# A change to a kernel

A Trainium2 kernel in Tile. Each change is traced through the code before it is run; then its result is given, and at the end why.

## The inputs

From the reference program:

~~~python
kernel_name = 'mk_conv_preact_d4_conv_nhwc192_a7f274'
~~~

The reference program's inputs, by name, type and shape:

~~~text
x: float32 [4, 64, 64, 192]
L0_conv_in_proj_w: float32 [4, 768, 192]
L0_conv_conv_w: float32 [4, 384, 4]
L0_conv_conv_b: float32 [4, 384]
L0_conv_x_proj_w: float32 [4, 44, 384]
L0_conv_dt_proj_w: float32 [4, 384, 12]
L0_conv_dt_proj_b: float32 [4, 384]
L0_conv_A_log: float32 [4, 384, 16]
L0_conv_D_skip: float32 [4, 384]
L0_conv_out_proj_w: float32 [4, 192, 384]
L0_conv_fc_w: float32 [192, 768]
L0_conv_fc_b: float32 [192]
L1_conv_in_proj_w: float32 [768, 192]
L1_conv_conv_w: float32 [384, 1, 3, 3]
L1_conv_conv_b: float32 [384]
L1_conv_x_proj_w: float32 [44, 384]
L1_conv_dt_w: float32 [384, 12]
L1_conv_dt_b: float32 [384]
L1_conv_A_logs: float32 [384, 16]
L1_conv_Ds: float32 [384]
L1_conv_ln_w: float32 [384]
L1_conv_ln_b: float32 [384]
L1_conv_out_proj_w: float32 [192, 384]
L2_conv_in_proj_w: float32 [192, 384]
L2_conv_conv_w: float32 [192, 1, 3, 3]
L2_conv_conv_b: float32 [192]
L2_conv_x_proj_w: float32 [4, 192, 44]
L2_conv_dt_w: float32 [4, 12, 192]
L2_conv_dt_b: float32 [4, 192]
L2_conv_A_logs: float32 [4, 192, 16]
L2_conv_Ds: float32 [4, 192]
L2_conv_ln_g: float32 [192]
L2_conv_ln_b: float32 [192]
L2_conv_out_w: float32 [192, 192]
L3_conv_in_proj_w: float32 [768, 192]
L3_conv_conv_w: float32 [384, 1, 3, 3]
L3_conv_conv_b: float32 [384]
L3_conv_x_proj_weight: float32 [4, 44, 384]
L3_conv_dt_projs_weight: float32 [4, 384, 12]
L3_conv_dt_projs_bias: float32 [4, 384]
L3_conv_A_logs: float32 [1536, 16]
L3_conv_Ds: float32 [1536]
L3_conv_ln_gamma: float32 [384]
L3_conv_ln_beta: float32 [384]
L3_conv_out_proj_w: float32 [192, 384]
~~~

## The kernel

This version passes the check below.

~~~python
from contextlib import ExitStack, contextmanager
import concourse.bass as bass
import concourse.tile as tile
from concourse import mybir
from concourse.masks import make_identity
F32 = mybir.dt.float32
AF = mybir.ActivationFunctionType
ALU = mybir.AluOpType
AX = mybir.AxisListType
PSUM = bass.MemoryType.PSUM
DRAM = bass.MemoryType.DRAM
NLE = "natural_log_exp_and_others"
NB, C, H, W = 4, 192, 64, 64
L = H * W
HP = 96
T = 512
NCH = L // T
R = T // W
NS = 16
DR = 12
NG = 4
NT = 2
POOL_SHORT = 2, 7
POOL_LONG = 1, 3
GN_EPS = 1e-5
LN_EPS = 1e-5
def img(ap):
    return ap.rearrange("p (h w) -> p h w", w=W)
def rows(ap):
    return ap.rearrange("p (r w) -> p r w", w=W)
class Net:
    def __init__(self, tc, d, const):
        self.tc, self.nc, self.d = tc, tc.nc, d
        self.pinned = {}
        nc = self.nc
        self.ident = const.tile([128, 128], F32, tag="ident", name="ident")
        make_identity(nc, self.ident)
        self.gmat = const.tile([HP, HP], F32, tag="gmat", name="gmat")
        nc.sync.dma_start(self.gmat, d["gmat"])
        self.mean_w = {}
        for p, n in ((128, 384), (96, 192)):
            m = const.tile([p, p], F32, tag=f"mean{n}", name=f"mean{n}")
            nc.vector.memset(m, 1.0 / n)
            self.mean_w[n] = m
    @contextmanager
    def behind(self, instructions):
        with ExitStack() as stack:
            for i in instructions:
                stack.enter_context(self.tc.issue_after(i.ins))
            yield
    def load_x(self, pool, x_src, key):
        x = pool.tile([HP, 2, L], F32, tag="x", name=f"x_{key}")
        for q in range(4):
            s = slice(q * (L // 4), (q + 1) * (L // 4))
            self.nc.sync.dma_start(x[:, :, s], x_src[:, :, s])
        return x
    def rsqrt(self, pool, out, v, shape, key):
        nc = self.nc
        t = pool.tile(shape, F32, tag="rsq", name=f"rsq_{key}")
        nc.scalar.activation(t, v, AF.Ln)
        nc.scalar.activation(out, t, AF.Exp, scale=-0.5)
        nc.vector.tensor_tensor(t, out, out, ALU.mult)
        nc.vector.tensor_tensor(t, t, v, ALU.mult)
        nc.vector.tensor_scalar(t, t, -0.5, 1.5, ALU.mult, ALU.add)
        nc.vector.tensor_tensor(out, out, t, ALU.mult)
    def stats(self, keep, pool, pp, x, key):
        nc = self.nc
        sums = pool.tile([HP, 2], F32, tag="sums", name=f"sums_{key}")
        nc.vector.tensor_reduce(sums, x, AX.X, ALU.add)
        ps = pp.tile([HP, 2], F32, tag="gps", bufs=1, name=f"gm_{key}")
        nc.tensor.matmul(ps, self.gmat, sums, start=True, stop=True)
        mean = keep.tile([HP, 2], F32, tag="mean", name=f"mean_{key}")
        nc.vector.tensor_copy(mean, ps)
        neg = pool.tile([HP, 2], F32, tag="neg", name=f"neg_{key}")
        nc.vector.tensor_scalar(neg, mean, -1.0, None, ALU.mult)
        part = pool.tile([HP, 2, 4], F32, tag="part", name=f"part_{key}")
        for k in range(2):
            for q in range(4):
                n = L // 4
                junk = pool.tile([HP, n], F32, tag="junk", bufs=2, name=f"junk_{key}{k}{q}")
                nc.scalar.activation(
                    junk, x[:, k, q * n : (q + 1) * n], AF.Square, bias=neg[:, k : k + 1],
                    accum_out=part[:, k, q : q + 1],
                )
        sq = pool.tile([HP, 2], F32, tag="sums", name=f"sq_{key}")
        nc.vector.tensor_reduce(sq, part, AX.X, ALU.add)
        ps = pp.tile([HP, 2], F32, tag="gps", bufs=1, name=f"gv_{key}")
        nc.tensor.matmul(ps, self.gmat, sq, start=True, stop=True)
        v = pool.tile([HP, 2], F32, tag="gvar", name=f"v_{key}")
        nc.vector.tensor_scalar(v, ps, GN_EPS, None, ALU.add)
        rstd = keep.tile([HP, 2], F32, tag="rstd", name=f"rstd_{key}")
        self.rsqrt(pool, rstd, v, [HP, 2], f"g{key}")
        return mean, rstd
    def normalize(self, out, x, norm):
        mean, rstd = norm
        for k in range(2):
            self.nc.vector.tensor_scalar(
                out[:, k], x[:, k], mean[:, k : k + 1], rstd[:, k : k + 1],
                ALU.subtract, ALU.mult,
            )
    def conv(self, pool, pp, xn, xc, sums, P, nb, w_u, cpack, taps, shape, interior, borders, snake, key):
        nc = self.nc
        k = len(taps)
        r0, c0 = interior
        wu = pool.tile([HP, 2, nb * P], F32, tag="wu", name=f"wu_{key}")
        nc.sync.dma_start(wu, w_u)
        cp = pool.tile([P, nb, cpack.shape[-1]], F32, tag="cp", name=f"cp_{key}")
        nc.sync.dma_start(cp, cpack)
        def silu(o, v, b):
            bias = cp[:, b, k : k + 1]
            if not snake:
                return nc.scalar.activation(o, v, AF.Silu, bias=bias)
            nc.scalar.activation(o[:, 0::2, :], v[:, 0::2, :], AF.Silu, bias=bias)
            return nc.scalar.activation(o[:, 1::2, ::-1], v[:, 1::2, :], AF.Silu, bias=bias)
        done = []
        for b in [*range(1, nb), 0]:
            pad = pool.tile([P, *shape], F32, tag="pad", bufs=nb, name=f"pad_{key}{b}")
            for sl in borders:
                nc.gpsimd.memset(pad[(slice(None), *sl)], 0.0)
            for ch in range(NCH):
                pu = pp.tile([P, T], F32, tag="pu", bufs=4, name=f"pu_{key}{b}{ch}")
                for h in range(2):
                    nc.tensor.matmul(
                        pu, wu[:, h, b * P : (b + 1) * P], xn[:, h, ch * T : (ch + 1) * T],
                        start=h == 0, stop=h == 1,
                    )
                nc.scalar.copy(pad[:, r0 + ch * R : r0 + (ch + 1) * R, c0 : c0 + W], rows(pu))
            if b:
                acc = img(sums[:, b, :])
                for i, (tr, tcol) in enumerate(taps):
                    v = pad[:, tr : tr + H, tcol : tcol + W]
                    if i == 0:
                        nc.vector.tensor_scalar(acc, v, cp[:, b, :1], None, ALU.mult)
                    else:
                        nc.vector.scalar_tensor_tensor(
                            acc, v, cp[:, b, i : i + 1], acc, ALU.mult, ALU.add
                        )
                done.append(silu(img(xc[:, b, :]), acc, b))
                continue
            diag = pool.tile([P, k, P], F32, tag="diag", name=f"dg_{key}")
            nc.vector.tensor_tensor(
                diag,
                self.ident[:P, None, :P].to_broadcast([P, k, P]),
                cp[:, b, :k, None].to_broadcast([P, k, P]),
                ALU.mult,
            )
            for ch in range(NCH):
                pc = pp.tile([P, T], F32, tag="pc", bufs=3, name=f"pc_{key}{ch}")
                for i, (tr, tcol) in enumerate(taps):
                    nc.tensor.matmul(
                        pc, diag[:, i, :],
                        pad[:, tr + ch * R : tr + (ch + 1) * R, tcol : tcol + W],
                        start=i == 0, stop=i == k - 1,
                    )
                done.append(silu(rows(xc[:, b, ch * T : (ch + 1) * T]), rows(pc), b))
        return done
    def conv1d(self, pool, pp, xn, xc, sums, w_u, cpack, cols, rev, key):
        taps = [6 - k if rev else k for k in range(4)]
        if cols:
            return self.conv(
                pool, pp, xn, xc, sums, 128, 3, w_u, cpack, [(t, 0) for t in taps], (H + 6, W), (3, 0),
                [(slice(0, 3),), (slice(H + 3, H + 6),)], False, key,
            )
        return self.conv(
            pool, pp, xn, xc, sums, 128, 3, w_u, cpack, [(0, t) for t in taps], (H, W + 6), (0, 3),
            [(slice(None), slice(0, 3)), (slice(None), slice(W + 3, W + 6))], False, key,
        )
    def conv2d(self, pool, pp, xn, xc, sums, P, nb, w_u, cpack, snake, key):
        return self.conv(
            pool, pp, xn, xc, sums, P, nb, w_u, cpack, [(i, j) for i in range(3) for j in range(3)],
            (H + 2, W + 2), (1, 1),
            [(slice(0, 1),), (slice(H + 1, H + 2),),
             (slice(1, H + 1), slice(0, 1)), (slice(1, H + 1), slice(W + 1, W + 2))],
            snake, key,
        )
    def keep(self, ins):
        engine = ins.ins.engine
        prev = self.pinned.get(engine)
        if prev is not None:
            self.tc.add_manual_dep(
                ins.ins, prev.name,
                mybir.DependencyInfo(mybir.DependencyClass.NoSync, mybir.DependencyReason.DATA),
                reason="program order",
            )
        self.pinned[engine] = ins.ins
        return ins
    def scans(self, sp, pp, dp, xc, y, P, nb, dirs, short, snake):
        nc, keep = self.nc, self.keep
        zeros = None
        if short:
            zeros = sp.tile([P, NT, R], F32, tag="zeros", bufs=1, name=f"zeros_{dirs[0][3]}")
            keep(nc.vector.memset(zeros, 0.0))
        def view(t, b, ci, cols):
            if cols:
                return img(t[:, b, :])[:, :, ci * R : (ci + 1) * R].rearrange("p h w -> p w h")
            return rows(t[:, b, ci * T : (ci + 1) * T])
        class Direction:
            pass
        def direction(i):
            w, cols, rev, key = dirs[i]
            o = Direction()
            o.cols, o.rev, o.key, o.first = cols, rev, key, i == 0
            o.xw = sp.tile([P, nb, DR + 2 * NS], F32, tag="xw", bufs=2, name=f"xw_{key}")
            keep(nc.sync.dma_start(o.xw, w["x"]))
            o.dtw = sp.tile([DR, nb * P], F32, tag="dtw", bufs=2, name=f"dtw_{key}")
            keep(nc.sync.dma_start(o.dtw, w["dt"]))
            o.vec = vec = sp.tile([P, nb, 2 + NS], F32, tag="vec", bufs=2, name=f"vec_{key}")
            keep(nc.sync.dma_start(vec, w["vec"]))
            if w.get("twice"):
                keep(nc.vector.tensor_tensor(vec[:, :, 0:1], vec[:, :, 0:1], vec[:, :, 0:1], ALU.add))
            o.A = sp.tile([P, nb, NS], F32, tag="A", bufs=2, name=f"A_{key}")
            keep(nc.scalar.activation(o.A, vec[:, :, 2:], AF.Exp))
            keep(nc.vector.tensor_scalar(o.A, o.A, -1.0, None, ALU.mult))
            o.dgD = sp.tile([P, nb, P], F32, tag="dgD", bufs=2, name=f"dgD_{key}")
            keep(nc.gpsimd.tensor_tensor(
                o.dgD,
                self.ident[:P, None, :P].to_broadcast([P, nb, P]),
                vec[:, :, 1:2].to_broadcast([P, nb, P]),
                ALU.mult,
            ))
            if not short:
                o.carry = sp.tile([P, nb, NS], F32, tag="carry", bufs=2, name=f"carry_{key}")
                keep(nc.gpsimd.memset(o.carry, 0.0))
            return o
        class Chunk:
            pass
        chunks = []
        for i in range(len(dirs)):
            for ci in range(NCH)[:: -1 if dirs[i][2] else 1]:
                c = Chunk()
                c.i, c.ci, c.key = i, ci, f"{dirs[i][3]}{ci}"
                chunks.append(c)
        def p_dir(c):
            prev = chunks[c.n - 1].o if c.n else None
            c.o = prev if prev and chunks[c.n - 1].i == c.i else direction(c.i)
            c.B, c.C, c.py = {}, {}, {}
        def p_px(c):
            c.px = pp.tile([DR + 2 * NS, T], F32, tag="pxd", bufs=1, name=f"px_{c.key}")
            for b in range(nb):
                keep(nc.tensor.matmul(
                    c.px, c.o.xw[:, b, :], view(xc, b, c.ci, c.o.cols), start=b == 0, stop=b == nb - 1
                ))
        def p_dbl(c):
            c.dbl = sp.tile([DR + 2 * NS, T], F32, tag="dbl", bufs=2, name=f"dbl_{c.key}")
            keep(nc.scalar.copy(c.dbl, c.px))
            c.bc = dp.tile([2 * NS, T], F32, tag="bc", bufs=3, name=f"bc_{c.key}")
            keep(nc.sync.dma_start(c.bc, c.dbl[DR:, :]))
            c.delta = sp.tile([P, nb, T], F32, tag="delta", bufs=2, name=f"delta_{c.key}")
        def p_pd(b):
            def f(c):
                c.pd = pp.tile([P, T], F32, tag="pxd", bufs=1, name=f"pd_{c.key}{b}")
                keep(nc.tensor.matmul(
                    c.pd, c.o.dtw[:, b * P : (b + 1) * P], c.dbl[:DR, :], start=True, stop=True
                ))
            return f
        def p_pre(b):
            def f(c):
                keep(nc.scalar.activation(c.delta[:, b, :], c.pd, AF.Identity, bias=c.o.vec[:, b, 0:1]))
            return f
        def p_softplus(c):
            keep(nc.scalar.activation(c.delta, c.delta, AF.Softplus))
        def p_du(c):
            c.du = sp.tile([P, nb, T], F32, tag="du", bufs=2, name=f"du_{c.key}")
            x = xc.rearrange("p b (h w) -> p b h w", w=W)
            if c.o.cols:
                x = x[:, :, :, c.ci * R : (c.ci + 1) * R].rearrange("p b h w -> p b w h")
            else:
                x = x[:, :, c.ci * R : (c.ci + 1) * R, :]
            du, delta = (v.rearrange("p b (r w) -> p b r w", w=W) for v in (c.du, c.delta))
            keep(nc.gpsimd.tensor_tensor(du, delta, x, ALU.mult))
        prepare = [p_dir, p_px, p_dbl]
        for b in range(nb):
            prepare += [p_pd(b), p_pre(b)]
        prepare += [p_softplus, p_du]
        def load(c, g):
            s = g * NG
            c.B[g] = sp.tile([P, NG, T], F32, tag="B", bufs=2, name=f"B_{c.key}_{g}")
            keep(nc.sync.dma_start(c.B[g], c.bc[s : s + NG, :].partition_broadcast(P)))
            c.C[g] = sp.tile([P, NG, T], F32, tag="C", bufs=2, name=f"C_{c.key}_{g}")
            keep(nc.sync.dma_start(c.C[g], c.bc[NS + s : NS + s + NG, :].partition_broadcast(P)))
        class Tile:
            pass
        per_chunk = NS // NT * nb
        share = POOL_SHORT if short else POOL_LONG
        tiles = []
        for n, c in enumerate(chunks):
            c.n = n
            for j in range(NS // NT):
                for b in range(nb):
                    t = Tile()
                    t.c, t.b, t.j, t.n0 = c, b, j, j * NT
                    t.g, t.half = t.n0 // NG, j % (NG // NT)
                    k = len(tiles)
                    t.pool_c = (k + 1) * share[0] // share[1] > k * share[0] // share[1]
                    t.key = f"{c.key}_{t.n0}{b}"
                    tiles.append(t)
        def decay(t):
            c, o = t.c, t.c.o
            t.dA = pp.tile([P, NT, T], F32, tag="dA", bufs=2, name=f"dA_{t.key}")
            for n in range(NT):
                k = t.n0 + n
                keep(nc.scalar.activation(
                    t.dA[:, n, :], c.delta[:, t.b, :], AF.Exp, scale=o.A[:, t.b, k : k + 1]
                ))
            if short:
                starts = t.dA.rearrange("p n (s w) -> p n s w", w=W)[:, :, :, W - 1 if o.rev else 0]
                keep(nc.scalar.copy(starts, zeros))
        def inflow(t):
            s = t.half * NT
            t.u = sp.tile([P, NT, T], F32, tag="u", bufs=3, name=f"u_{t.key}")
            keep(nc.gpsimd.tensor_tensor(
                t.u, t.c.du[:, t.b, None, :].to_broadcast([P, NT, T]),
                t.c.B[t.g][:, s : s + NT, :], ALU.mult,
            ))
        def scan(t):
            o = t.c.o
            t.h = t.dA
            if t.pool_c:
                t.h = sp.tile([P, NT, T], F32, tag="h", bufs=2, name=f"h_{t.key}")
            if short:
                af, uf, hf = (x.rearrange("p n t -> p (n t)") for x in (t.dA, t.u, t.h))
                if o.rev:
                    af, uf, hf = af[:, ::-1], uf[:, ::-1], hf[:, ::-1]
                keep(nc.vector.tensor_tensor_scan(hf, af, uf, 0.0, ALU.mult, ALU.add))
                return
            for n in range(NT):
                af, uf, hf = t.dA[:, n, :], t.u[:, n, :], t.h[:, n, :]
                if o.rev:
                    af, uf, hf = af[:, ::-1], uf[:, ::-1], hf[:, ::-1]
                k = t.n0 + n
                keep(nc.vector.tensor_tensor_scan(
                    hf, af, uf, o.carry[:, t.b, k : k + 1], ALU.mult, ALU.add
                ))
        def save_carry(t):
            o = t.c.o
            keep(nc.scalar.copy(
                o.carry[:, t.b, t.n0 : t.n0 + NT], t.h[:, :, 0 if o.rev else T - 1]
            ))
        def outflow(t, engine):
            s = t.half * NT
            t.cm = sp.tile([P, NT, T], F32, tag="c", bufs=3, name=f"c_{t.key}")
            keep(engine.tensor_tensor(t.cm, t.h, t.c.C[t.g][:, s : s + NT, :], ALU.mult))
        def total(t):
            c, b = t.c, t.b
            if t.j == 0:
                py = pp.tile([P, T], F32, tag=f"py{b}", bufs=1, name=f"py_{c.key}_{b}")
                c.py[b] = py
                keep(nc.tensor.matmul(
                    py, c.o.dgD[:, b, :], view(xc, b, c.ci, c.o.cols), start=True, stop=False
                ))
                if not c.o.first:
                    keep(nc.tensor.matmul(
                        py, self.ident[:P, :P], view(y, b, c.ci, c.o.cols), start=False, stop=False
                    ))
            for n in range(NT):
                keep(nc.tensor.matmul(
                    c.py[b], self.ident[:P, :P], t.cm[:, n, :], start=False, stop=t.n0 + n == NS - 1
                ))
        def store(t):
            c = t.c
            o, ps = view(y, t.b, c.ci, c.o.cols), rows(c.py[t.b])
            if snake:
                keep(nc.scalar.copy(o[:, 0::2, :], ps[:, 0::2, :]))
                keep(nc.scalar.copy(o[:, 1::2, ::-1], ps[:, 1::2, :]))
            else:
                keep(nc.scalar.copy(o, ps))
        first = chunks[0]
        for f in prepare:
            f(first)
        load(first, 0)
        at = {2 + (per_chunk - 7) * i // (len(prepare) - 1): f for i, f in enumerate(prepare)}
        assert len(at) == len(prepare)
        N = len(tiles)
        decay(tiles[0])
        inflow(tiles[0])
        inflow(tiles[1])
        late = None
        for s in range(N + 1):
            t = tiles[s] if s < N else None
            if s + 1 < N:
                decay(tiles[s + 1])
            if t:
                scan(t)
            if s + 4 < N and tiles[s + 4].b == 0 and tiles[s + 4].half == 0:
                load(tiles[s + 4].c, tiles[s + 4].g)
            if s + 2 < N:
                inflow(tiles[s + 2])
            if s and tiles[s - 1].pool_c:
                outflow(tiles[s - 1], nc.gpsimd)
            if t and not t.pool_c:
                outflow(t, nc.vector)
            if t and not short:
                save_carry(t)
            if s:
                total(tiles[s - 1])
                if tiles[s - 1].j == NS // NT - 1:
                    store(tiles[s - 1])
            if t and t.c.n + 1 < len(chunks):
                f = at.get(s - t.c.n * per_chunk)
                if f:
                    f(chunks[t.c.n + 1])
    def layernorm(self, pool, pp, y, P, nb, gamma, key):
        nc = self.nc
        ones = self.mean_w[P * nb]
        for ch in range(NCH):
            s = slice(ch * T, (ch + 1) * T)
            k = f"{key}{ch}"
            pm = pp.tile([P, T], F32, tag="pm", bufs=2, name=f"pm_{k}")
            for b in range(nb):
                nc.tensor.matmul(pm, ones, y[:, b, s], start=b == 0, stop=b == nb - 1)
            sq = pool.tile([P, nb, T], F32, tag="sq", bufs=2, name=f"sq_{k}")
            for b in range(nb):
                nc.vector.tensor_tensor(y[:, b, s], y[:, b, s], pm, ALU.subtract)
                nc.scalar.activation(sq[:, b, :], y[:, b, s], AF.Square)
            pv = pp.tile([P, T], F32, tag="pv", bufs=2, name=f"pv_{k}")
            for b in range(nb):
                nc.tensor.matmul(pv, ones, sq[:, b, :], start=b == 0, stop=b == nb - 1)
            v = pool.tile([P, T], F32, tag="v", bufs=2, name=f"v_{k}")
            nc.vector.tensor_scalar(v, pv, LN_EPS, None, ALU.add)
            r = pool.tile([P, T], F32, tag="r", bufs=2, name=f"r_{k}")
            self.rsqrt(pool, r, v, [P, T], k)
            for b in range(nb):
                nc.vector.scalar_tensor_tensor(
                    y[:, b, s], y[:, b, s], gamma[:, b, :], r, ALU.mult, ALU.mult
                )
    def gate_out(self, pool, pp, y, P, nb, wz, wo, beta, x_src, norm, acc_src, bias, dst, key):
        nc = self.nc
        for ch in range(NCH):
            s = slice(ch * T, (ch + 1) * T)
            k = f"{key}{ch}"
            x = pool.tile([HP, 2, T], F32, tag="gx", bufs=3, name=f"gx_{k}")
            nc.sync.dma_start(x, x_src[:, :, s])
            acc = x
            if acc_src is not x_src:
                acc = pool.tile([HP, 2, T], F32, tag="ga", bufs=3, name=f"ga_{k}")
                nc.sync.dma_start(acc, acc_src[:, :, s])
            xn = pool.tile([HP, 2, T], F32, tag="gn", bufs=2, name=f"gn_{k}")
            self.normalize(xn, x, norm)
            o = pool.tile([P, nb, T], F32, tag="go", bufs=2, name=f"go_{k}")
            for b in range(nb):
                pz = pp.tile([P, T], F32, tag="pz", bufs=3, name=f"pz_{k}{b}")
                for h in range(2):
                    nc.tensor.matmul(
                        pz, wz[:, h, b * P : (b + 1) * P], xn[:, h, :], start=h == 0, stop=h == 1
                    )
                z = pool.tile([P, T], F32, tag="gz", bufs=3, name=f"gz_{k}{b}")
                nc.scalar.activation(z, pz, AF.Silu)
                if beta is None:
                    nc.vector.tensor_tensor(o[:, b, :], y[:, b, s], z, ALU.mult)
                else:
                    nc.vector.scalar_tensor_tensor(
                        o[:, b, :], y[:, b, s], beta[:, b, :], z, ALU.add, ALU.mult
                    )
            res = pool.tile([HP, 2, T], F32, tag="gr", bufs=3, name=f"gr_{k}")
            for h in range(2):
                po = pp.tile([HP, T], F32, tag="po", bufs=2, name=f"po_{k}{h}")
                for b in range(nb):
                    nc.tensor.matmul(
                        po, wo[:, b, h * HP : (h + 1) * HP], o[:, b, :],
                        start=b == 0, stop=b == nb - 1,
                    )
                if bias is None:
                    nc.vector.tensor_tensor(res[:, h, :], po, acc[:, h, :], ALU.add)
                else:
                    nc.vector.scalar_tensor_tensor(
                        res[:, h, :], po, bias[:, h, :], acc[:, h, :], ALU.add, ALU.add
                    )
            nc.sync.dma_start(dst[:, :, s], res)
    def layer0(self, x_src, dst, dp):
        tc, nc, d = self.tc, self.nc, self.d
        P, nb = 128, 3
        with tc.tile_pool(name="a_keep", bufs=1) as keep:
            norm = None
            for i in range(4):
                key = f"a{i}"
                cols, rev = i >= 2, i % 2 == 1
                xc = keep.tile([P, nb, L], F32, tag="xc", name=f"xc_{key}")
                y = keep.tile([P, nb, L], F32, tag="y", name=f"y_{key}")
                with tc.tile_pool(name=f"{key}_p1", bufs=1) as pool, tc.tile_pool(
                    name=f"{key}_p1ps", bufs=1, space=PSUM
                ) as pp:
                    x = self.load_x(pool, x_src, key)
                    if norm is None:
                        nc.scalar.preload_act_table_set(NLE)
                        norm = self.stats(keep, pool, pp, x, key)
                    self.normalize(x, x, norm)
                    silu = self.conv1d(
                        pool, pp, x, xc, y,
                        d["a_in"][i].rearrange("(k p) m -> p k m", p=HP)[:, :, :384],
                        d["a_conv"][i].rearrange("(b p) k -> p b k", p=P),
                        cols, rev, key,
                    )
                with tc.tile_pool(name=f"{key}_p2", bufs=1) as sp, tc.tile_pool(
                    name=f"{key}_p2ps", bufs=1, space=PSUM
                ) as pp:
                    with self.behind(silu):
                        self.keep(nc.scalar.preload_act_table_set(NLE))
                    w = {
                        "x": d["a_x"][i].rearrange("(b p) k -> p b k", p=P),
                        "dt": d["a_dt"][i],
                        "vec": d["a_vec"][i].rearrange("(b p) k -> p b k", p=P),
                    }
                    self.scans(sp, pp, dp, xc, y, P, nb, [(w, cols, rev, key)], True, False)
                with tc.tile_pool(name=f"{key}_p3", bufs=1) as pool, tc.tile_pool(
                    name=f"{key}_p3ps", bufs=1, space=PSUM
                ) as pp:
                    wz = pool.tile([HP, 2, 384], F32, tag="wz", name=f"wz_{key}")
                    nc.sync.dma_start(
                        wz, d["a_in"][i].rearrange("(k p) m -> p k m", p=HP)[:, :, 384:]
                    )
                    ow = pool.tile([HP, 2, 384], F32, tag="ow", name=f"ow_{key}")
                    nc.sync.dma_start(ow, d["a_out"][i].rearrange("(k p) m -> p k m", p=HP))
                    part = (i + 2) % 4 * C
                    fw = pool.tile([HP, 2, C], F32, tag="fw", name=f"fw_{key}")
                    nc.sync.dma_start(
                        fw, d["a_fc"][part : part + C, :].rearrange("(k p) m -> p k m", p=HP)
                    )
                    wo = pool.tile([P, nb, C], F32, tag="wo", name=f"wo_{key}")
                    for b in range(nb):
                        pw = pp.tile([P, C], F32, tag="pw", bufs=1, name=f"pw_{key}{b}")
                        for h in range(2):
                            nc.tensor.matmul(
                                pw, ow[:, h, b * P : (b + 1) * P], fw[:, h, :],
                                start=h == 0, stop=h == 1,
                            )
                        nc.scalar.copy(wo[:, b, :], pw)
                    bias = None
                    if i == 0:
                        bias = pool.tile([HP, 2, 1], F32, tag="fcb", name=f"fcb_{key}")
                        nc.sync.dma_start(bias, d["a_fcb"].rearrange("(k p) o -> p k o", p=HP))
                    self.gate_out(
                        pool, pp, y, P, nb, wz, wo, None, x_src, norm,
                        x_src if i == 0 else dst, bias, dst, key,
                    )
    def layer(self, name, x_src, dst, dp, P, nb, dirs, snake, twice):
        tc, nc, d = self.tc, self.nc, self.d
        inner = P * nb
        cv = d[f"{name}_conv"].rearrange("(b p) k -> p b k", p=P)
        w_in = d[f"{name}_in"].rearrange("(k p) m -> p k m", p=HP)
        with tc.tile_pool(name=f"{name}_keep", bufs=1) as keep:
            xc = keep.tile([P, nb, L], F32, tag="xc", name=f"xc_{name}")
            y = keep.tile([P, nb, L], F32, tag="y", name=f"y_{name}")
            with tc.tile_pool(name=f"{name}_p1", bufs=1) as pool, tc.tile_pool(
                name=f"{name}_p1ps", bufs=1, space=PSUM
            ) as pp:
                x = self.load_x(pool, x_src, name)
                nc.scalar.preload_act_table_set(NLE)
                norm = self.stats(keep, pool, pp, x, name)
                self.normalize(x, x, norm)
                silu = self.conv2d(
                    pool, pp, x, xc, y, P, nb, w_in[:, :, :inner], cv, snake, name
                )
            with tc.tile_pool(name=f"{name}_p2", bufs=1) as sp, tc.tile_pool(
                name=f"{name}_p2ps", bufs=1, space=PSUM
            ) as pp:
                with self.behind(silu):
                    self.keep(nc.scalar.preload_act_table_set(NLE))
                jobs = []
                for k, cols, rev in dirs:
                    w = {
                        "x": d[f"{name}_x"][k].rearrange("(b p) m -> p b m", p=P),
                        "dt": d[f"{name}_dt"][k],
                        "vec": d[f"{name}_vec"][k].rearrange("(b p) m -> p b m", p=P),
                        "twice": twice,
                    }
                    jobs.append((w, cols, rev, f"{name}{k}"))
                self.scans(sp, pp, dp, xc, y, P, nb, jobs, False, snake)
            with tc.tile_pool(name=f"{name}_p3", bufs=1) as pool, tc.tile_pool(
                name=f"{name}_p3ps", bufs=1, space=PSUM
            ) as pp:
                ln = pool.tile([P, nb, 2], F32, tag="ln", name=f"ln_{name}")
                nc.sync.dma_start(ln, d[f"{name}_ln"].rearrange("(b p) k -> p b k", p=P))
                self.layernorm(pool, pp, y, P, nb, ln[:, :, 0:1], name)
            with tc.tile_pool(name=f"{name}_p4", bufs=1) as pool, tc.tile_pool(
                name=f"{name}_p4ps", bufs=1, space=PSUM
            ) as pp:
                ln = pool.tile([P, nb, 2], F32, tag="ln", name=f"lnb_{name}")
                nc.sync.dma_start(ln, d[f"{name}_ln"].rearrange("(b p) k -> p b k", p=P))
                wz = pool.tile([HP, 2, inner], F32, tag="wz", name=f"wz_{name}")
                nc.sync.dma_start(wz, w_in[:, :, inner:])
                wo = pool.tile([P, nb, C], F32, tag="wo", name=f"wo_{name}")
                nc.sync.dma_start(wo, d[f"{name}_out"].rearrange("(b p) m -> p b m", p=P))
                self.gate_out(
                    pool, pp, y, P, nb, wz, wo, ln[:, :, 1:2], x_src, norm, x_src, None, dst, name
                )
def halves(ap):
    return ap.rearrange("(k p) t -> p k t", p=HP)
def net(tc, d):
    layers = "abcd"
    with tc.tile_pool(name="const", bufs=1) as const, tc.tile_pool(
        name="xs", bufs=1, space=DRAM
    ) as xs, tc.tile_pool(name="bcs", bufs=1, space=DRAM) as dp:
        n = Net(tc, d, const)
        for im in range(NB):
            x = [halves(d["x"][im])]
            for l in range(len(layers) - 1):
                x.append(halves(xs.tile([C, L], F32, tag=f"x{l}", name=f"x{l}")))
            x.append(halves(d["out"][im]))
            four = [(0, False, False), (1, False, True), (2, True, False), (3, True, True)]
            last = [(0, False, False), (1, True, False), (2, False, True), (3, True, True)]
            for l, name in enumerate(layers):
                if name == "a":
                    n.layer0(x[l], x[l + 1], dp)
                elif name == "b":
                    n.layer("b", x[l], x[l + 1], dp, 128, 3, four[:1], True, False)
                elif name == "c":
                    n.layer("c", x[l], x[l + 1], dp, 96, 2, four, False, True)
                else:
                    n.layer("d", x[l], x[l + 1], dp, 128, 3, last, False, False)
def laid_out(v):
    import numpy as np
    def cat(*parts):
        return np.concatenate(parts, axis=-1)
    a = {k[8:]: np.asarray(x) for k, x in v.items() if k.startswith("L0_conv_")}
    b = {k[8:]: np.asarray(x) for k, x in v.items() if k.startswith("L1_conv_")}
    c = {k[8:]: np.asarray(x) for k, x in v.items() if k.startswith("L2_conv_")}
    e = {k[8:]: np.asarray(x) for k, x in v.items() if k.startswith("L3_conv_")}
    col = lambda x: x[..., None]
    group = np.arange(HP) // 6
    out = {
        "x": np.asarray(v["x"]).transpose(0, 3, 1, 2).reshape(NB, C, L),
        "gmat": ((group[:, None] == group[None, :]) / (6.0 * L)).astype(np.float32),
        "a_in": a["in_proj_w"].transpose(0, 2, 1),
        "a_conv": cat(a["conv_w"], col(a["conv_b"])),
        "a_x": a["x_proj_w"].transpose(0, 2, 1),
        "a_dt": a["dt_proj_w"].transpose(0, 2, 1),
        "a_vec": cat(col(a["dt_proj_b"]), col(a["D_skip"]), a["A_log"]),
        "a_out": a["out_proj_w"],
        "a_fc": a["fc_w"].T,
        "a_fcb": col(a["fc_b"]),
        "b_in": b["in_proj_w"].T,
        "b_conv": cat(b["conv_w"].reshape(384, 9), col(b["conv_b"])),
        "b_x": b["x_proj_w"].T[None],
        "b_dt": b["dt_w"].T[None],
        "b_vec": cat(col(b["dt_b"]), col(b["Ds"]), b["A_logs"])[None],
        "b_ln": cat(col(b["ln_w"]), col(b["ln_b"])),
        "b_out": b["out_proj_w"].T,
        "c_in": c["in_proj_w"],
        "c_conv": cat(c["conv_w"].reshape(192, 9), col(c["conv_b"])),
        "c_x": c["x_proj_w"],
        "c_dt": c["dt_w"],
        "c_vec": cat(col(c["dt_b"]), col(c["Ds"]), c["A_logs"]),
        "c_ln": cat(col(c["ln_g"]), col(c["ln_b"])),
        "c_out": c["out_w"],
        "d_in": e["in_proj_w"].T,
        "d_conv": cat(e["conv_w"].reshape(384, 9), col(e["conv_b"])),
        "d_x": e["x_proj_weight"].transpose(0, 2, 1),
        "d_dt": e["dt_projs_weight"].transpose(0, 2, 1),
        "d_vec": cat(
            col(e["dt_projs_bias"]), col(e["Ds"].reshape(4, 384)), e["A_logs"].reshape(4, 384, 16)
        ),
        "d_ln": cat(col(e["ln_gamma"]), col(e["ln_beta"])),
        "d_out": e["out_proj_w"].T,
    }
    return {k: np.ascontiguousarray(x) for k, x in out.items()}
def kernel(**inputs):
    import concourse.bacc as bacc
    import numpy as np
    from concourse.bass_utils import run_bass_kernel_spmd
    nc = bacc.Bacc("TRN2", target_bir_lowering=False, num_devices=1)
    arrays, d = {}, {}
    for name, a in laid_out(inputs).items():
        arrays[f"in_{name}"] = a
        d[name] = nc.dram_tensor(
            f"in_{name}", a.shape, mybir.dt.from_np(a.dtype), kind="ExternalInput"
        ).ap()
    d["out"] = nc.dram_tensor("out", (NB, C, L), F32, kind="ExternalOutput").ap()
    with tile.TileContext(nc) as tc:
        net(tc, d)
    r = run_bass_kernel_spmd(nc, [arrays], core_ids=[0])
    out = r.results[0]["out"].reshape(NB, C, H, W).transpose(0, 2, 3, 1)
    return np.ascontiguousarray(out)
~~~

## The check

Each version is built for the chip and then run in the instruction-level simulator with its race detector on. The run must end, and the outputs must be finite and agree with the reference within bounds. A version can fail by a data race, a semaphore race, a deadlock, NaN or inf, wrong values, a read of memory that it has not written, or a refusal by the build. The simulator fills memory that was never written with NaN and refuses most reads of bytes that still belong to an earlier tile. Tile gives a tile its slot at its first write; tiles of one tag take their slots in the order in which the code first writes them, while other ready work may be reordered; a deadlock over slots is found when the kernel is built.

## Change 1, to the kernel above

~~~diff
--- before.py
+++ after.py
@@ -204,13 +204,16 @@
             keep(nc.sync.dma_start(o.xw, w["x"]))
             o.dtw = sp.tile([DR, nb * P], F32, tag="dtw", bufs=2, name=f"dtw_{key}")
             keep(nc.sync.dma_start(o.dtw, w["dt"]))
-            o.vec = vec = sp.tile([P, nb, 2 + NS], F32, tag="vec", bufs=2, name=f"vec_{key}")
-            keep(nc.sync.dma_start(vec, w["vec"]))
+            o.vec = sp.tile([P, nb, 2 + NS], F32, tag="vec", bufs=2, name=f"vec_{key}")
+            keep(nc.sync.dma_start(o.vec, w["vec"]))
+            return o
+        def constants(o, w):
+            key, vec = o.key, o.vec
             if w.get("twice"):
                 keep(nc.vector.tensor_tensor(vec[:, :, 0:1], vec[:, :, 0:1], vec[:, :, 0:1], ALU.add))
             o.A = sp.tile([P, nb, NS], F32, tag="A", bufs=2, name=f"A_{key}")
             keep(nc.scalar.activation(o.A, vec[:, :, 2:], AF.Exp))
-            keep(nc.vector.tensor_scalar(o.A, o.A, -1.0, None, ALU.mult))
+            keep(nc.gpsimd.tensor_scalar(o.A, o.A, -1.0, None, ALU.mult))
             o.dgD = sp.tile([P, nb, P], F32, tag="dgD", bufs=2, name=f"dgD_{key}")
             keep(nc.gpsimd.tensor_tensor(
                 o.dgD,
@@ -221,7 +224,6 @@
             if not short:
                 o.carry = sp.tile([P, nb, NS], F32, tag="carry", bufs=2, name=f"carry_{key}")
                 keep(nc.gpsimd.memset(o.carry, 0.0))
-            return o
         class Chunk:
             pass
         chunks = []
@@ -232,23 +234,32 @@
                 chunks.append(c)
         def p_dir(c):
             prev = chunks[c.n - 1].o if c.n else None
-            c.o = prev if prev and chunks[c.n - 1].i == c.i else direction(c.i)
+            c.new = not prev or chunks[c.n - 1].i != c.i
+            c.o = direction(c.i) if c.new else prev
             c.B, c.C, c.py = {}, {}, {}
+            c.sums = [0] * nb
+        def p_const(c):
+            if c.new:
+                constants(c.o, dirs[c.i][0])
+        def bank(n, b, shape, name):
+            return pp.tile(shape, F32, tag=f"bank{(b - n) % (nb + 1)}", bufs=1, name=name)
+        def spare(c, shape, name):
+            return bank(max(c.n - 1, 0), nb, shape, name)
         def p_px(c):
-            c.px = pp.tile([DR + 2 * NS, T], F32, tag="pxd", bufs=1, name=f"px_{c.key}")
+            c.px = spare(c, [DR + 2 * NS, T], f"px_{c.key}")
             for b in range(nb):
                 keep(nc.tensor.matmul(
                     c.px, c.o.xw[:, b, :], view(xc, b, c.ci, c.o.cols), start=b == 0, stop=b == nb - 1
                 ))
         def p_dbl(c):
-            c.dbl = sp.tile([DR + 2 * NS, T], F32, tag="dbl", bufs=2, name=f"dbl_{c.key}")
+            c.dbl = sp.tile([DR + 2 * NS, T], F32, tag="dbl", bufs=1, name=f"dbl_{c.key}")
             keep(nc.scalar.copy(c.dbl, c.px))
             c.bc = dp.tile([2 * NS, T], F32, tag="bc", bufs=3, name=f"bc_{c.key}")
             keep(nc.sync.dma_start(c.bc, c.dbl[DR:, :]))
             c.delta = sp.tile([P, nb, T], F32, tag="delta", bufs=2, name=f"delta_{c.key}")
         def p_pd(b):
             def f(c):
-                c.pd = pp.tile([P, T], F32, tag="pxd", bufs=1, name=f"pd_{c.key}{b}")
+                c.pd = spare(c, [P, T], f"pd_{c.key}{b}")
                 keep(nc.tensor.matmul(
                     c.pd, c.o.dtw[:, b * P : (b + 1) * P], c.dbl[:DR, :], start=True, stop=True
                 ))
@@ -268,21 +279,25 @@
                 x = x[:, :, c.ci * R : (c.ci + 1) * R, :]
             du, delta = (v.rearrange("p b (r w) -> p b r w", w=W) for v in (c.du, c.delta))
             keep(nc.gpsimd.tensor_tensor(du, delta, x, ALU.mult))
-        prepare = [p_dir, p_px, p_dbl]
+        prepare = [p_dir, p_px, p_dbl, p_const]
         for b in range(nb):
             prepare += [p_pd(b), p_pre(b)]
         prepare += [p_softplus, p_du]
-        def load(c, g):
-            s = g * NG
+        def load_B(t):
+            c, g = t.c, t.g
             c.B[g] = sp.tile([P, NG, T], F32, tag="B", bufs=2, name=f"B_{c.key}_{g}")
-            keep(nc.sync.dma_start(c.B[g], c.bc[s : s + NG, :].partition_broadcast(P)))
+            keep(nc.sync.dma_start(c.B[g], c.bc[g * NG : (g + 1) * NG, :].partition_broadcast(P)))
+        def load_C(t):
+            c, g = t.c, t.g
             c.C[g] = sp.tile([P, NG, T], F32, tag="C", bufs=2, name=f"C_{c.key}_{g}")
-            keep(nc.sync.dma_start(c.C[g], c.bc[NS + s : NS + s + NG, :].partition_broadcast(P)))
+            keep(nc.sync.dma_start(
+                c.C[g], c.bc[NS + g * NG : NS + (g + 1) * NG, :].partition_broadcast(P)
+            ))
         class Tile:
             pass
         per_chunk = NS // NT * nb
         share = POOL_SHORT if short else POOL_LONG
-        tiles = []
+        tiles, due = [], 0
         for n, c in enumerate(chunks):
             c.n = n
             for j in range(NS // NT):
@@ -290,8 +305,9 @@
                     t = Tile()
                     t.c, t.b, t.j, t.n0 = c, b, j, j * NT
                     t.g, t.half = t.n0 // NG, j % (NG // NT)
-                    k = len(tiles)
-                    t.pool_c = (k + 1) * share[0] // share[1] > k * share[0] // share[1]
+                    t.starts = b == 0 and t.half == 0
+                    t.pool_c = j + 1 < NS // NT and due >= share[1]
+                    due += share[0] - (share[1] if t.pool_c else 0)
                     t.key = f"{c.key}_{t.n0}{b}"
                     tiles.append(t)
         def decay(t):
@@ -307,7 +323,7 @@
                 keep(nc.scalar.copy(starts, zeros))
         def inflow(t):
             s = t.half * NT
-            t.u = sp.tile([P, NT, T], F32, tag="u", bufs=3, name=f"u_{t.key}")
+            t.u = sp.tile([P, NT, T], F32, tag="u", bufs=4, name=f"u_{t.key}")
             keep(nc.gpsimd.tensor_tensor(
                 t.u, t.c.du[:, t.b, None, :].to_broadcast([P, NT, T]),
                 t.c.B[t.g][:, s : s + NT, :], ALU.mult,
@@ -338,13 +354,15 @@
             ))
         def outflow(t, engine):
             s = t.half * NT
-            t.cm = sp.tile([P, NT, T], F32, tag="c", bufs=3, name=f"c_{t.key}")
+            t.cm = sp.tile(
+                [P, NT, T], F32, tag="cp" if t.pool_c else "c", bufs=2 if t.pool_c else 3,
+                name=f"c_{t.key}",
+            )
             keep(engine.tensor_tensor(t.cm, t.h, t.c.C[t.g][:, s : s + NT, :], ALU.mult))
         def total(t):
             c, b = t.c, t.b
-            if t.j == 0:
-                py = pp.tile([P, T], F32, tag=f"py{b}", bufs=1, name=f"py_{c.key}_{b}")
-                c.py[b] = py
+            if c.sums[b] == 0:
+                py = c.py[b] = bank(c.n, b, [P, T], f"py_{c.key}_{b}")
                 keep(nc.tensor.matmul(
                     py, c.o.dgD[:, b, :], view(xc, b, c.ci, c.o.cols), start=True, stop=False
                 ))
@@ -353,8 +371,9 @@
                         py, self.ident[:P, :P], view(y, b, c.ci, c.o.cols), start=False, stop=False
                     ))
             for n in range(NT):
+                c.sums[b] += 1
                 keep(nc.tensor.matmul(
-                    c.py[b], self.ident[:P, :P], t.cm[:, n, :], start=False, stop=t.n0 + n == NS - 1
+                    c.py[b], self.ident[:P, :P], t.cm[:, n, :], start=False, stop=c.sums[b] == NS
                 ))
         def store(t):
             c = t.c
@@ -367,34 +386,42 @@
         first = chunks[0]
         for f in prepare:
             f(first)
-        load(first, 0)
-        at = {2 + (per_chunk - 7) * i // (len(prepare) - 1): f for i, f in enumerate(prepare)}
+        for t in tiles[:5]:
+            if t.starts:
+                load_B(t)
+        for t in tiles[:2]:
+            if t.starts:
+                load_C(t)
+        at = {2 + (per_chunk - (8 if nb > 2 else 6)) * i // (len(prepare) - 1): f for i, f in enumerate(prepare)}
         assert len(at) == len(prepare)
         N = len(tiles)
         decay(tiles[0])
-        inflow(tiles[0])
-        inflow(tiles[1])
-        late = None
-        for s in range(N + 1):
+        for t in tiles[:3]:
+            inflow(t)
+        for s in range(N + 4):
             t = tiles[s] if s < N else None
             if s + 1 < N:
                 decay(tiles[s + 1])
             if t:
                 scan(t)
-            if s + 4 < N and tiles[s + 4].b == 0 and tiles[s + 4].half == 0:
-                load(tiles[s + 4].c, tiles[s + 4].g)
-            if s + 2 < N:
-                inflow(tiles[s + 2])
-            if s and tiles[s - 1].pool_c:
+            if s + 5 < N and tiles[s + 5].starts:
+                load_B(tiles[s + 5])
+            if s + 2 < N and tiles[s + 2].starts:
+                load_C(tiles[s + 2])
+            if s + 3 < N:
+                inflow(tiles[s + 3])
+            if 0 < s <= N and tiles[s - 1].pool_c:
                 outflow(tiles[s - 1], nc.gpsimd)
             if t and not t.pool_c:
                 outflow(t, nc.vector)
             if t and not short:
                 save_carry(t)
-            if s:
+            if 0 < s <= N and not tiles[s - 1].pool_c:
                 total(tiles[s - 1])
-                if tiles[s - 1].j == NS // NT - 1:
-                    store(tiles[s - 1])
+            if 3 < s < N + 3 and tiles[s - 3].pool_c:
+                total(tiles[s - 3])
+            if 3 <= s < N + 3 and tiles[s - 3].j == NS // NT - 1:
+                store(tiles[s - 3])
             if t and t.c.n + 1 < len(chunks):
                 f = at.get(s - t.c.n * per_chunk)
                 if f:
~~~

### Trace

1. The diff, in order.
- `direction` now only loads `xw`, `dtw` and `vec`. `constants` doubles the bias, makes `A` (negation moved to `nc.gpsimd.tensor_scalar`), `dgD` and `carry`.
- `p_dir` sets `c.new` and `c.sums`; `p_const` is new.
- PSUM tags `pxd` and `py{b}` become `bank{(b - n) % (nb + 1)}`, bufs=1.
- `dbl` goes from 2 buffers to 1.
- `load` splits into `load_B` (5 tiles ahead) and `load_C` (2 ahead).
- `pool_c` comes from the running count `due` and is never set at j=7.
- `u` goes from 3 to 4 buffers; tag `cp` (2) is added beside `c` (3).
- `total` counts `c.sums`; Pool totals run at idx+3, the others at idx+1, and stores at idx+3. The `at` steps change and the loop runs to N+3.

2. Constants. `p_const` is index 3 of `prepare`, before the first `p_pd`/`p_pre`, so `vec[:, :, 0:1]` is doubled before it is a bias. `A` and `dgD` are SBUF operands, which GpSimd can access. Cores work on their own partitions, and both Pool operations keep partitions aligned. `c.n` is set in the tile loop before `f(first)`. This closes.

3. PSUM size. `dA` is 2*512*4 = 4096 bytes, two banks, times 2 = 4 banks. With nb=3 there are four `bank` tags: 8 of 8. With nb=2 the total is 7.

4. Bank rotation, nb=3, 24 tiles per chunk. Chunk 0 uses banks 0,1,2 and spare 3. Chunk 1's `py` use 3,0,1, and its spare is 2, chunk 0's b=2 bank. That bank is stored at 23+3 = 26 (relative step 2); `p_px` for chunk 2 runs at relative 3. Chunk 1's b=1 total is at 26 at the earliest, while chunk 0's b=0 store is at 24. The `at` keys are 2,3,4,6,7,9,10,12,13,15,16,18: twelve distinct. For nb=2 they are 2 to 10 and 12: ten distinct. This closes.

5. Loads and lead. nb=3: `p_du` at 18, `load_B` of the next chunk at 19, `inflow` at 21. nb=2: 12, 11 and 13; `load_B` needs only `bc`, written at 4. Groups at tiles 0 and 4 (nb=2) are both preloaded by `tiles[:5]`, and tile 8 at s=3. B of group G is loaded at 4G-5, after the last inflow of G-2 at 4G-8. C is loaded at 4G-2, after the last outflow at 4G-4. `dbl` with one buffer is rewritten a chunk after its last `p_pd`. These close.

6. Could `3 < s` drop a total? Tile 0 has `due` 0, so it is not Pool. For nb=2, a Pool tile of j=6 (idx 12) totals at 15, after vector tile 14 in the same step; `c.sums[b] == NS` puts `stop` on the true last matmul. Could three Pool tiles in a row jam `cp`? The highest `due` entering a chunk is 6 for share 1/3 (6, 4, then 2) and 14 for 2/7 (14, 9, then 4): two in a row at most. This closes.

7. Does a new direction read `y` after the previous direction's store? nb=3: the last b=0 tile is at n*24-3 and stored at n*24; the read is at n*24+1 or later. The same gap holds for b=1 and b=2. nb=2: the last b=1 tile is n*16-1, stored at n*16+2, while tile n*16+1 totals at n*16+2 if it is not Pool, and `total(tiles[s - 1])` stands before `store(tiles[s - 3])`. So `due` decides.

8. `due` entering nb=2 chunks is 0,4,5,3,4,5,3,... Chunk 8 enters with 5: its tiles 0 and 1 are both Pool, so the first totals come at relative 3, after the stores. Chunk 16 enters with 4: tile 0 is Pool, leaving 2, so tile 1 is a vector tile. `total` for b=1 at s=258 reads `y` before `store(tiles[255])`, also at s=258. Chunk 24 enters with 3: tile 1 is again a vector tile, and the whole ci=7 column chunk of b=1 is read before direction 2's sum is stored. Code order makes this an ordered read of the old value; direction 2's part is then lost when direction 3 stores. That would be finite wrong values in layer c.

9. SBUF space: net growth is u +4096, cp +8192, dbl -2048, so the total needs bytes. Layer b or d, nb=3, per partition:
- const: 512 + 384 + 512 + 384 = 1792.
- keep: `xc` and `y` at 3*4096*4 = 49152 each = 98304; `mean` and `rstd` at 8 bytes, padded to 32 each = 64.
- `xw` 528, padded to 544, x2 = 1088; `dtw` 1536x2 = 3072; `vec` 216, padded to 224, x2 = 448; `A` 384; `dgD` 3072; `carry` 384. Together 8448.
- `dbl` 2048; `delta` 12288; `du` 12288; `B` 16384; `C` 16384; `u` 16384; `h` 8192; `c` 12288; `cp` 8192. Together 104448.

The sum is 1792 + 98304 + 64 + 8448 + 104448 = 213056.

10. The Trainium skill's SBUF page gives 224 KiB active less 16 KiB of DMA-descriptor scratch, about 208 KiB, or 212992 bytes. The demand is 64 bytes over. Without any padding the sum is 212960, only 32 bytes under, with nothing counted for constants the builder itself may keep. The version before needed 213056 - 4096 - 8192 + 2048 = 202816, which fits.

11. Layer a: no `carry` (-384), `zeros` 64 more: 212736, which fits. Layer c, nb=2, is far smaller. So the first pool over the limit would be `b_p2`, and layer d's equals it.

12. Weighing. Two faults stand. The space excess in `b_p2` is met when the kernel is built, before any value exists, but its margin is 64 bytes and rests on the 32-byte padding and the 208 KiB figure. The stale `y` read in layer c at chunks 16 and 24 holds on every schedule and would give wrong values if the build goes through. The forecast is a refusal for lack of SBUF space, with wrong values as the next candidate.

Verdict before the run: the build refuses it (chance of passing: 4 in 100).

### Result

The version was refused by the build.

~~~text
ValueError: Not enough space for pool "b_p2" with 110.25 kb per partition, max_allocated=0 in MemoryType.SB. There was 110.03125 kb per partition left
  Pool allocated at kernel.py:580
  line 696, in kernel: net(tc, d)
  line 617, in net: with tc.tile_pool(name="const", bufs=1) as const, tc.tile_pool(
~~~

## Trying a fix

Step 9 found the excess: its 8448 + 104448 = 112896 bytes are the message's 110.25 kb for `b_p2`. The 110.03125 kb left is 112672 bytes, so 224 are missing, not 64. Step 8's late `store` in layer c needs mending too.

~~~diff
--- before.py
+++ after.py
@@ -203,5 +203,5 @@
             o.xw = sp.tile([P, nb, DR + 2 * NS], F32, tag="xw", bufs=2, name=f"xw_{key}")
             keep(nc.sync.dma_start(o.xw, w["x"]))
-            o.dtw = sp.tile([DR, nb * P], F32, tag="dtw", bufs=2, name=f"dtw_{key}")
+            o.dtw = sp.tile([DR, nb * P], F32, tag="dtw", bufs=1, name=f"dtw_{key}")
             keep(nc.sync.dma_start(o.dtw, w["dt"]))
             o.vec = sp.tile([P, nb, 2 + NS], F32, tag="vec", bufs=2, name=f"vec_{key}")
@@ -417,10 +417,10 @@
             if t and not short:
                 save_carry(t)
+            if 3 <= s < N + 3 and tiles[s - 3].j == NS // NT - 1:
+                store(tiles[s - 3])
             if 0 < s <= N and not tiles[s - 1].pool_c:
                 total(tiles[s - 1])
             if 3 < s < N + 3 and tiles[s - 3].pool_c:
                 total(tiles[s - 3])
-            if 3 <= s < N + 3 and tiles[s - 3].j == NS // NT - 1:
-                store(tiles[s - 3])
             if t and t.c.n + 1 < len(chunks):
                 f = at.get(s - t.c.n * per_chunk)
~~~

One `dtw` buffer frees 1536 bytes, leaving 111360 for `b_p2` and layer d's equal pool. A new direction's load follows the old direction's last `p_pd`, issued a chunk earlier, so no slot cycle arises. A stored tile has j=7; its total ran at s-2 and any j=6 Pool total by s-2, so the store may stand first. Layer c then reads updated `y`. The remaining risk is a later fault that the refusal hid. Chance of passing: 86 in 100.

The patched version passed the check.

The run confirms the patch for the check; the patched version was not run on a chip. It cures both faults: the pool is 1312 bytes under what was left, and `store` now precedes the same step's `total`. The two hunks were not run apart, so neither is proven alone. It gives up the second `dtw` buffer, and so loading a direction's `dtw` while the previous one is still read. `xw` with `bufs=1` would free 544 bytes, also enough.

## Why change 1 failed

All slots of a pool must fit in what the pools already open leave; the message applies that rule. Before the change `b_p2` needed 102656 bytes, since the change added 10240 net, and that left about 10 KB free.

The second rule is that a read takes the value that the code before it wrote: the direction's first `total` must stand after the previous direction's `store`. Before the change a j=7 tile was stored in the step after its scan, right after its `total` and before any later tile's, so the store always came first.

On a chip. The build refuses this version, so no program exists and nothing reaches a chip.

The trace in hindsight. The forecast was right. Steps 9 and 10 decided it, and step 9's sum for the pool matches the message to the byte.

Step 10's "The demand is 64 bytes over" is false: the excess is 224. Step 12's "its margin is 64 bytes" repeats it. Against the assumed 212992 bytes, the message implies 100320 outside the pool where step 9 has 100160; the printed lines do not explain those 160 bytes.

The refusal settles whether the pool fits. Steps 7 and 8 named a second fault, the read of `y` before the store in layer c. The recount of `due` confirms chunks 16 and 24, though no run showed its values: the failing version was never built. The patched version does not have it, since `store(tiles[s - 3])` now precedes both totals.

To carry over. When a change adds buffers to a pool that already nearly fills SBUF, sum every tag times its `bufs` in bytes, padded, for the widest layer, and leave a margin for bytes outside the printed pools.
